# A change to a kernel

A Trainium2 kernel in raw Bass. Each change is traced through the code before it is run; then its result is given, and at the end why.

## The inputs

From the reference program:

~~~python
kernel_name = 'mk_conv_attn_hybrid_d4_conv_nchw1024_r4_160d8e'
~~~

The reference program's inputs, by name, type and shape:

~~~text
x: float32 [16, 256, 14, 14]
L0_conv_w1: float32 [64, 256, 1, 1]
L0_conv_b1: float32 [64]
L0_conv_g1: float32 [64]
L0_conv_be1: float32 [64]
L0_conv_w2: float32 [64, 64, 3, 3]
L0_conv_b2: float32 [64]
L0_conv_g2: float32 [64]
L0_conv_be2: float32 [64]
L0_conv_w3: float32 [256, 64, 1, 1]
L0_conv_b3: float32 [256]
L0_conv_g3: float32 [256]
L0_conv_be3: float32 [256]
L0_conv_residual_scale: float32 [1]
L1_conv_Wf: float32 [64, 256]
L1_conv_bf: float32 [64]
L1_conv_gf: float32 [64]
L1_conv_btf: float32 [64]
L1_conv_mf: float32 [64]
L1_conv_vf: float32 [64]
L1_conv_Wg: float32 [64, 256]
L1_conv_bg: float32 [64]
L1_conv_gg: float32 [64]
L1_conv_btg: float32 [64]
L1_conv_mg: float32 [64]
L1_conv_vg: float32 [64]
L1_conv_Wh: float32 [64, 256]
L1_conv_bh: float32 [64]
L1_conv_Wv: float32 [256, 64]
L1_conv_bv: float32 [256]
L2_attn_w_attn: float32 [256, 768]
L2_attn_b_attn: float32 [768]
L2_attn_w_proj: float32 [256, 256]
L2_attn_b_proj: float32 [256]
L2_ffn_norm_w: float32 [256]
L2_ffn_wq: float32 [256, 512]
L2_ffn_keys: float32 [8, 64, 2, 32]
L2_ffn_expert_down: float32 [4096, 256]
L2_ffn_expert_up: float32 [4096, 256]
L3_attn_Wq: float32 [256, 128]
L3_attn_Wk: float32 [256, 128]
L3_attn_Wv: float32 [256, 128]
L3_attn_Wout: float32 [128, 256]
L3_attn_bout: float32 [256]
L3_ffn_router_w: float32 [256, 8]
L3_ffn_w1: float32 [8, 256, 1024]
L3_ffn_b1: float32 [8, 1024]
L3_ffn_w2: float32 [8, 1024, 256]
L3_ffn_b2: float32 [8, 256]
~~~

## The kernel

This version passes the check below. Parts that the changes do not touch are left out, as marked.

~~~python
import concourse.bass as bass
from concourse import mybir
from contextlib import ExitStack
F32 = mybir.dt.float32
BF16 = mybir.dt.bfloat16
U32 = mybir.dt.uint32
ALU = mybir.AluOpType
ACT = mybir.ActivationFunctionType
LN_EXP = "natural_log_exp_and_others"
AX_X = mybir.AxisListType.X
LN_EPS, RMS_EPS = 1e-5, 1e-5
P = 128
B, C, HI, WI = 16, 256, 14, 14
HW = HI * WI
NT = B * HW
KC = C // P
TH = HW // 2
def wait(eng, semaphore, value):
    if isinstance(value, int) and value <= 0:
        return
    eng.wait_ge(semaphore, value)
# ... lines 22 to 26 left out
class Chain:
    def __init__(self, eng, semaphore):
        self.eng, self.sem = eng, semaphore
        self.base, self.k, self.start, self.per = 0, 0, 0, None
    def turn(self, n, units=1):
        if isinstance(n, int) and n == 0:
            self.start, self.k = self.k, 0
            self.base = self.start
        else:
            if self.per is None:
                self.per = self.k
            assert self.k == self.per and self.per % units == 0
            self.base, self.k = self.start + n * (self.per // units), 0
    def step(self, ins):
        ins.then_inc(self.sem, 1)
        self.k += 1
    def wait(self, but=0):
        self.eng.wait_ge(self.sem, self.base + self.k - but)
# ... lines 45 to 55 left out
    def sb(self, name, shape, dt=F32):
        return self.ctx.enter_context(self.nc.sbuf_tensor(f"{self.name}_{name}", shape, dt))
    def ps(self, name, shape=(P, 512), dt=F32):
        return self.ctx.enter_context(self.nc.psum_tensor(f"{self.name}_{name}_ps", list(shape), dt))
    def sem(self, name):
        s = self.nc.alloc_semaphore(f"{self.name}_{name}")
        self.sems.append(s)
        return s
# ... lines 64 to 67 left out
def constants(nc, S):
    ident = S.sb("ident", [P, P])
# ... lines 70 to 196 left out
def l0_conv(nc, x_dram, w, x, ident):
# ... lines 198 to 210 left out
    with Scope(nc, "l0") as S:
# ... lines 212 to 250 left out
        LOW, HIGH = slice(0, MID), slice(MID, P)
# ... lines 252 to 345 left out
        def _(act):
# ... lines 347 to 356 left out
            for j, c in enumerate(ORDER):
                dst = padded_rows(c)[LOW, :, 1:1 + HI, 1:1 + WI]
                nc.scalar.activation(dst, cps[c][LOW, 0:N].rearrange("p (b h w) -> p b h w", b=IPC, h=HI),
                                     ACT.Relu, scale=scale[LOW, 0:1], bias=shift[LOW, 0:1]).then_inc(padded_low, 1)
# ... lines 361 to 367 left out
            for c in range(NPAIR):
                nc.scalar.activation(y2[:, c, :].rearrange("p (r w) -> p r w", w=WI),
                                     cps[c][:, 0:IPC * NW].rearrange("p (r w) -> p r w", w=RW)[:, :, 0:WI],
                                     ACT.Relu, scale=scale[:, 1:2], bias=shift[:, 1:2]).then_inc(act2_done, 1)
            for i in range(HELD):
                act.wait_ge(conv3_done, i + 1)
                nc.scalar.activation(y3[:, i, :], bank3(i)[:, 0:N], ACT.Copy).then_inc(y3_out, 1)
            rstd_of(2, slice(2, 4), 4)
            for i, (c, k, h) in enumerate(TILES):
                act.wait_ge(sum_done, i + 1)
                nc.scalar.activation(x_tile(i), y3[:, i, :], ACT.Relu, bias=shift3[:, k:k + 1]).then_inc(res_done, 1)
            act.wait_ge(res_done, len(TILES))
        @block.vector
        def _(dve):
# ... lines 382 to 387 left out
            nc.vector.tensor_copy(w1t[:, :, :].rearrange("p k (d m) -> p k d m", d=2),
                                  cps[7][:, 0:KC * MID].rearrange("p (k m) -> p k m", k=KC).unsqueeze(2).broadcast_to([P, KC, 2, MID])).then_inc(w1_ready, 1)
# ... lines 390 to 415 left out
            affine(0, slice(0, 1), gam1, bet1).then_inc(aff_ready, 1)
# ... lines 417 to 433 left out
            nc.vector.tensor_tensor(mv[:, 1, 1:2], mv[:, 1, 1:2], dev[:, :], ALU.add).then_inc(var_ready, 1)
            centre(slice(1, 2), bias2, mv[:, 1:2, 0])
            affine(1, slice(1, 2), gam2, bet2).then_inc(aff_ready, 1)
# ... lines 437 to 452 left out
            nc.vector.tensor_scalar(shift3[:, :], shift[:, 2:4], rsc[:, 4:5], None, ALU.mult).then_inc(aff_ready, 1)
            dve.wait_ge(aff_ready, 3)
            for i, (c, k, h) in enumerate(TILES):
                src = y3[:, i, :] if i < HELD else bank3(i)[:, 0:N]
                nc.vector.scalar_tensor_tensor(y3[:, i, :], src, scale3[:, k:k + 1], x_tile(i), ALU.mult, ALU.add).then_inc(sum_done, 1)
def l1_attention(nc, x, expert_in, out_rows, w, ident):
# ... lines 459 to 461 left out
    with Scope(nc, "l1") as S:
# ... lines 463 to 487 left out
        w_in, consts, w_turned, w_ready = S.sem("w_in"), S.sem("consts"), S.sem("w_turned"), S.sem("w_ready")
# ... lines 489 to 508 left out
        def _(sp):
# ... lines 510 to 517 left out
            def body(n, p):
                wait(sp, h_done, n - 1)
                sp.dma_start(xi[p][:, :, :], image(x, n)).then_inc(xi_in[p], 16)
                for rows, width, top in ((expert_in, C + 2, 0), (out_rows, C, 1)):
                    sp.dma_start(rows[bass.ds(top + n * HW, HW), :].rearrange("(t q) d -> q t d", q=TH),
                                 blank[:, 0:width].unsqueeze(1).broadcast_to([TH, 2, width])).then_inc(blanked, 16)
# ... lines 524 to 531 left out
        def _(pe):
# ... lines 533 to 539 left out
            pe.wait_ge(w_ready, 1)
# ... lines 541 to 561 left out
            def turn(n, p):
                pe.wait_ge(pn_ready, n + 1)
                wait(pe, pt_ready, n - 1)
                for t in range(2):
                    for u in range(2):
                        mm = nc.tensor.transpose(pt_ps[p][0:TH, u * HW + t * TH:u * HW + (t + 1) * TH], pn[p][:, t, u * TH:(u + 1) * TH],
                                                 ident[0:TH, 0:TH])
                mm.then_inc(t_done, 1)
# ... lines 570 to 592 left out
        def _(act):
# ... lines 594 to 607 left out
            def mixed_out(n, p):
                act.wait_ge(h_done, n - p + 2)
                wait(act, z_done, n - 1)
                nc.scalar.activation(ht[p][:, :, :], h_ps[0:TH, 2 * p * MID:(2 * p + 2) * MID].rearrange("q (t m) -> q t m", t=2),
                                     ACT.Copy).then_inc(h_ready, 1)
# ... lines 613 to 615 left out
            def both(i, last):
# ... lines 617 to 627 left out
                for p in range(2):
# ... lines 629 to 631 left out
                    nc.scalar.activation(pt[p][:, :, :], pt_ps[p][0:TH, 0:2 * HW].rearrange("p (u t) -> p u t", u=2), ACT.Copy).then_inc(pt_ready, 1)
# ... lines 633 to 642 left out
        def _(dve):
            dve.wait_ge(w_turned, 1)
            nc.vector.tensor_copy(wt[:, :, :, :], a_ps[0][:, 0:KC * 3 * MID].rearrange("p (k j m) -> p k j m", k=KC, j=3))
            nc.vector.tensor_copy(wvt[:, :], a_ps[1][0:MID, 0:C]).then_inc(w_ready, 1)
            dve.wait_ge(w_in, 16 * N_W)
            dve.wait_ge(rstd_ready, 1)
            nc.vector.tensor_tensor(scale[:, :], col[:, :, 1], rstd[:, :], ALU.mult).then_inc(link_s, 1)
            nc.vector.tensor_tensor(tmp[:, :], col[:, :, 0], col[:, :, 3], ALU.subtract).then_inc(link_s, 1)
            dve.wait_ge(link_s, 2)
            nc.vector.tensor_tensor(tmp[:, :], tmp[:, :], scale[:, :], ALU.mult).then_inc(link_s, 1)
            dve.wait_ge(link_s, 3)
            nc.vector.tensor_tensor(shift[:, :], tmp[:, :], col[:, :, 2], ALU.add).then_inc(aff_ready, 1)
            def both(i):
                for p in range(2):
# ... lines 657 to 660 left out
                    nc.vector.tensor_scalar(nm[p][:, :], inv[p][:, :], -SCALE, None, ALU.mult).then_inc(max_done, 1)
# ... lines 662 to 678 left out
def attention(nc, name, x, mean_w, ident, heads, causal, q_scale, out_scale, load_w, w_out, b_qkv, b_out):
# ... lines 680 to 712 left out
    with Scope(nc, name) as S:
# ... lines 714 to 747 left out
        w_ready, b_done, b_ready = S.sem("w_ready"), S.sem("b_done"), S.sem("b_ready")
# ... lines 749 to 772 left out
        def _(sp):
# ... lines 774 to 792 left out
            for n in range(-LEAD_A, B):
# ... lines 794 to 800 left out
                if a < B:
# ... lines 802 to 808 left out
                    for s, (dst, loads) in enumerate(((stq[a % NB], q_loads), (stk[a % NB], k_loads))):
                        sp.wait_ge(dumped[p][s], 16 * (a // 2 + 1))
                        for g0, g1, j0, j1 in loads:
# ... lines 812 to 814 left out
                            sp.dma_start(dst[g0 * D:g1 * D, :, :].rearrange("r h t -> r (h t)"), src).then_inc(stacked[a % NB], 16)
# ... lines 816 to 818 left out
        def _(pool):
            def add_halves(i):
                wait(pool, mean_done, i - 1)
                xi = image(x, i)
                nc.gpsimd.tensor_tensor(xs[i % 2][:, :], xi[:, 0, :], xi[:, 1, :], ALU.add).then_inc(summed, 1)
            def add_squares(i):
                pool.wait_ge(squared, i + 1)
                wait(pool, var_done, i)
                nc.gpsimd.tensor_tensor(ss[:, :], sq[:, 0, :], sq[:, 1, :], ALU.add).then_inc(sq_summed, 1)
# ... lines 828 to 832 left out
            def constants_in():
                nc.gpsimd.tensor_copy(ident_b[:, :], ident[0:TH, 0:TH]).then_inc(consts, 1)
# ... lines 835 to 863 left out
        def _(pe):
# ... lines 865 to 894 left out
            def turn_max(n):
# ... lines 896 to 898 left out
                nc.tensor.transpose(io_ps[1][0:2 * heads, 0:TH], mx[n % 2][:, :, :].rearrange("p h t -> p (h t)"),
                                    ident[0:TH, 0:TH]).then_inc(m_turned, 1)
# ... lines 901 to 957 left out
            for n in range(-LEAD_N, B + 1):
                i_n, a, s = n + LEAD_N, n + LEAD_A, n + LEAD_S
                if n == -LEAD_A:
                    pe.wait_ge(w_in, 16 * n_w)
                    pe.wait_ge(w_ready, 2)
# ... lines 963 to 973 left out
                if n == 0:
                    pe.wait_ge(filled, 2 * NB)
                    if b_qkv is not None:
                        pe.wait_ge(b_ready, 1)
# ... lines 978 to 1004 left out
        def _(act):
# ... lines 1006 to 1016 left out
            def projected(a, s):
# ... lines 1018 to 1020 left out
                if b_qkv is None:
                    nc.scalar.activation(full[s][:, :], io_ps[s][:, 0:MT * HW], ACT.Copy, scale=scale).then_inc(full_ready[s], 1)
# ... lines 1023 to 1055 left out
            ins.then_inc(w_ready, 1)
# ... lines 1057 to 1082 left out
        def _(dve):
            chain = Chain(dve, own)
            def centre(i):
                dve.wait_ge(mean_done, i + 1)
                wait(dve, v_done, i - 1)
                nc.vector.tensor_tensor(xn[i % 2][:, :, :], image(x, i), ln_ps[:, 0:HW].unsqueeze(1).broadcast_to([P, KC, HW]),
                                        ALU.subtract).then_inc(centred, 1)
            def scale(i):
                dve.wait_ge(rstd_ready, i + 1)
                nc.vector.tensor_tensor(xn[i % 2][:, :, :], xn[i % 2][:, :, :], rstd[:, :].unsqueeze(1).broadcast_to([P, KC, HW]),
                                        ALU.mult).then_inc(normed, 1)
# ... lines 1094 to 1100 left out
            def cut_rest(a, s):
# ... lines 1102 to 1104 left out
                nc.vector.tensor_tensor(pieces[s][:, 2, :], rest[s][:, :], pieces[s][:, 1, :], ALU.subtract).then_inc(cut[s], 1)
            def cut_max(n):
# ... lines 1107 to 1112 left out
                nc.vector.scalar_tensor_tensor(mrow[n % 2][:, 1, :], top, -1.0, mrow[n % 2][:, 0, :], ALU.mult, ALU.subtract).then_inc(m_cut, 1)
# ... lines 1114 to 1121 left out
            def normalize(n, b):
# ... lines 1123 to 1125 left out
                nc.vector.scalar_tensor_tensor(o[n % 2][:, b, :], o_ps[:, 0:HW], out_scale, rinv[e % 2][:, :], ALU.mult, ALU.mult).then_inc(o_ready, 1)
            def add_out(n):
                dve.wait_ge(proj_done, n + 1)
                for k in range(KC):
                    ins = nc.vector.scalar_tensor_tensor(image(x, n)[:, k, :], io_ps[1][:, k * HW:(k + 1) * HW], bo[:, k:k + 1],
                                                         image(x, n)[:, k, :], ALU.add, ALU.add)
                ins.then_inc(x_done, 1)
# ... lines 1133 to 1137 left out
            ins.then_inc(w_ready, 1)
            for n in range(-LEAD_N, B + 1):
                i_n, a, s = n + LEAD_N, n + LEAD_A, n + LEAD_S
                if n == -1:
                    dve.wait_ge(c_in, 16 * n_c)
                    if b_qkv is not None:
                        dve.wait_ge(b_done, 1)
                        nc.vector.scalar_tensor_tensor(bo[:, :], o_ps[:, 0:KC], out_scale, bo[:, :], ALU.mult, ALU.add).then_inc(b_ready, 1)
                        dve.wait_ge(b_ready, 1)
# ... lines 1147 to 1186 left out
def peer_ffn(nc, x, xn_dram, mean_w, w, ident):
    NH, NK, DK, TOP = 8, 64, 32, 16
    G16 = 2 * NH
    NP = NH * TOP
    TT = 128
    NTILE = 2
    CT = NTILE * TT
    NCHUNK = NT // CT
    HH, PP = NTILE * NH, NTILE * NP
    J = 32
    HT = TT // 2
    NHB = 2 * NTILE
    GT = HT // 4
    R = 4
# ... lines 1201 to 1205 left out
    with Scope(nc, "peer") as S:
# ... lines 1207 to 1209 left out
        oh_a = [S.sb(f"oh_a{p}", [P, HT, P], BF16) for p in range(2)]
        oh_h = [S.sb(f"oh_h{p}", [P, HT, J], BF16) for p in range(2)]
        oh_l = [S.sb(f"oh_l{p}", [P, HT, J], BF16) for p in range(2)]
# ... lines 1213 to 1220 left out
        v16, i16 = S.sb("v16", [TT, NTILE * G16, TOP]), S.sb("i16", [TT, NTILE * G16, TOP], U32)
        cv = sc[0]
        starts_b, ranks_b = S.sb("starts_b", [TT, TOP, TOP], BF16), S.sb("ranks_b", [TT, TOP, TOP], BF16)
        flat = [oh_a[p][0:TT, :, :].rearrange("t r k -> t (r k)") for p in range(2)]
        sel = [flat[p][:, 0:TOP * PP].rearrange("t (a k) -> t a k", a=TOP) for p in range(2)]
        def behind(p, word, words, dt):
            o = TOP * PP + 2 * word
            return flat[p][:, o:o + 2 * words].bitcast(dt)
        t1, t2, t3 = (behind(0, i * PP, PP, F32) for i in range(3))
        bits, col = behind(0, 3 * PP, PP, U32), behind(0, 4 * PP, PP, U32)
        pos_b, col_b = behind(0, 5 * PP, PP // 2, BF16), behind(0, 5 * PP + PP // 2, PP // 2, BF16)
        f16 = behind(0, 6 * PP, PP, F32).rearrange("t (h a) -> t h a", a=TOP)
        p16 = behind(0, 7 * PP, PP, U32).rearrange("t (h a) -> t h a", a=TOP)
# ... lines 1234 to 1240 stand in the diff
        sim_ps = [S.ps(f"sim{p}") for p in range(2)]
        tr_ps, out_ps = S.ps("tr"), S.ps("out")
        w_in, d_in, w_turned = S.sem("w_in"), S.sem("d_in"), S.sem("w_turned")
# ... lines 1244 to 1257 stand in the diff
        xn = up[:, :, :].rearrange("p j d -> p (j d)")[:, 0:KC * NT].rearrange("p (k t) -> p k t", k=KC)
        room = dt[:, :, :, :].rearrange("p k j e -> p (k j e)")
        def spot(o, n=1):
            return room[:, o * N:(o + n) * N]
        sq = [spot(2 * p, 2).rearrange("p (k t) -> p k t", k=KC) for p in range(2)]
        xs, ss, lnv, rs = ([spot(4 + 2 * i + p) for p in range(2)] for i in range(4))
        eps_col, nw = room[:, 12 * N:12 * N + 1], room[:, 12 * N + 1:12 * N + 1 + KC]
        mean_ps, var_ps = x_ps[0:2], x_ps[2:4]
        summed, mean_ready, centred, squared = S.sem("summed"), S.sem("mean_ready"), S.sem("centred"), S.sem("squared")
        sq_summed, var_ready, ln_ready, rs_ready = S.sem("sq_summed"), S.sem("var_ready"), S.sem("ln_ready"), S.sem("rs_ready")
        normed, stored, nw_loaded, eps_set = S.sem("normed"), S.sem("stored"), S.sem("nw_loaded"), S.sem("eps_set")
# ... lines 1269 to 1275 stand in the diff
            return dram.rearrange("(i h j) d -> h i j d", h=2, j=J)[h]
        def chunks(eng, chunk):
            for p in range(2):
                chunk(p, p, CT, CT)
            with eng.Fori(1, NCHUNK // 2 - 1) as i:
                for p in range(2):
                    chunk(2 * i + p, p, CT, CT)
            for p in range(2):
                chunk(NCHUNK - 2 + p, p, CT, CT if p == 0 else REST)
            chunk(NCHUNK, 0, REST, 0)
        def tile_rows(tokens):
            return [min(TT, tokens - t0) for t0 in range(0, tokens, TT)]
        @block.sync
        def _(sp):
# ... lines 1290 to 1306 left out
            for p in range(2):
                sp.dma_start(xc[p][:, :, :], xn_dram[:, :, p * CT:(p + 1) * CT].rearrange("k p t -> p k t")).then_inc(xc_in[p], 16)
# ... lines 1309 to 1315 left out
            def body(i):
                for p in range(2):
                    n = 2 * i + p
                    sp.wait_ge(h_done, NPAIR * (n + 1))
                    sp.dma_start(xc[p][:, :, :], xn_dram[:, :, bass.ds((n + 2) * CT, CT)].rearrange("k p t -> p k t")).then_inc(xc_in[p], 16)
            steps(sp, NCHUNK // 2 - 1, body)
            sp.wait_ge(h_done, NPAIR * (NCHUNK - 1))
            sp.dma_start(xc[0][:, :, 0:REST], xn_dram[:, :, NCHUNK * CT:NT].rearrange("k p t -> p k t")).then_inc(xc_in[0], 16)
        @block.gpsimd
        def _(pool):
# ... lines 1326 to 1332 left out
            def candidates(n, t):
                pool.wait_ge(halves_done, NTILE * n + t + 1)
# ... lines 1335 to 1337 left out
                for a0, na, nb in CAND:
# ... lines 1339 to 1344 left out
                    else:
                        out = out.rearrange("t h (a b) -> t h a b", a=na)
                        v1 = v1.unsqueeze(3).broadcast_to([TT, NH, na, nb])
                        v2 = v2.unsqueeze(2).broadcast_to([TT, NH, na, nb])
                    nc.gpsimd.tensor_tensor(out, v1, v2, ALU.add).then_inc(cand_ready, 1)
                    o += na * nb
            def index_steps(n):
                nc.gpsimd.tensor_copy(i16f, i16[:, :, :]).then_inc(i16_copied, 1)
                pool.wait_ge(i16_copied, n + 1)
                for half in range(2):
                    entries = i16f.rearrange("t (h w) a -> t w a h", w=2)[:, half, :, :]
                    nc.gpsimd.tensor_tensor(step16[:, half, 1:TOP, :], entries[:, 1:TOP, :], entries[:, 0:TOP - 1, :],
                                            ALU.subtract).then_inc(steps_ready, 1)
                    nc.gpsimd.tensor_copy(step16[:, half, 0, :], entries[:, 0, :]).then_inc(steps_ready, 1)
            def weigh(n, jp, cols):
# ... lines 1360 to 1368 stand in the diff
                for jp in range(NPAIR):
                    weigh(n, jp, now)
                    if jp in tables:
# ... lines 1372 to 1377 stand in the diff
            def mean(n):
                pe.wait_ge(summed, n + 1)
                wait(pe, centred, n - 1)
                nc.tensor.matmul(mean_ps[n % 2][:, 0:N], mean_w[:, :], xs[n % 2], start=True, stop=True).then_inc(mean_ready, 1)
            def variance(n):
# ... lines 1383 to 1385 left out
            def queries(n, p, cols):
                if isinstance(n, int) and n == 0:
                    pe.wait_ge(normed, 1)
                    source = xn
                else:
# ... lines 1391 to 1396 stand in the diff
                                              source[:, k, 0:cols], start=(k == 0), stop=(k == KC - 1))
                mm.then_inc(q_done, 1)
            def scores(n, t, rows):
                pe.wait_ge(q_ready, n + 1)
                if t > 0:
                    pe.wait_ge(sim_ready, NTILE * n + t)
                for m in range(4):
                    mm = nc.tensor.matmul(sim_ps[m // 2][0:rows, (m % 2) * 4 * NK:(m % 2 + 1) * 4 * NK], qt[:, m, t * TT:t * TT + rows],
                                          keys_b[:, m, :], start=True, stop=True)
                mm.then_inc(sim_done, 1)
            def hidden(n, p, cols):
                for jp in range(NPAIR):
                    b = jp % 4
                    if jp < 4:
                        pe.wait_ge(m_copied, 4 * NHB * n + 4 * (cols // HT) - 3 + jp)
                    else:
                        pe.wait_ge(gelu_done, NPAIR * n + jp - 3)
                    for jj in range(2):
                        for k in range(KC):
# ... lines 1416 to 1428 stand in the diff
                    if hb == 0:
                        wait(pe, gelu_done, NPAIR * n - 3 + q)
                    else:
                        pe.wait_ge(m_copied, 4 * NHB * n + 4 * (hb - 1) + q + 1)
                    for i in range(GT):
                        t = q * GT + i
                        nc.tensor.matmul(x_ps[q][:, i * J:(i + 1) * J], oh_a[hb % 2][:, t, :], oh_h[hb % 2][:, t, :], start=True, stop=False)
                        mm = nc.tensor.matmul(x_ps[q][:, i * J:(i + 1) * J], oh_a[hb % 2][:, t, :], oh_l[hb % 2][:, t, :], start=False, stop=True)
                    mm.then_inc(m_done, 1)
            def experts_out(n, cols, next_rows):
                wait(pe, x_done, n)
                for m in range(KC):
                    for j in range(J):
                        if m == 0 and j % 2 == 0:
# ... lines 1443 to 1452 stand in the diff
            mm.then_inc(w_turned, 1)
            for n in range(2):
                mean(n)
            for n in range(NLN):
                variance(n)
                if n + 2 < NLN:
                    mean(n + 2)
                if n == 1:
                    queries(0, 0, CT)
                if n == 3:
                    pe.wait_ge(keys_ready, 1)
                    scores(0, 0, TT)
# ... lines 1465 to 1468 left out
            for s in range(J // JS):
                pe.wait_ge(d_in, 32 * (s + 1))
                for r in range(4):
# ... lines 1472 to 1474 left out
                    for jj in range(2):
                        for k in range(KC):
                            j = 2 * r + jj
                            mm = nc.tensor.transpose(x_ps[i % 4][:, (2 * jj + k) * P:(2 * jj + k + 1) * P],
                                                     stage[s % 2][:, j * C + k * P:j * C + (k + 1) * P], ident[:, :])
# ... lines 1480 to 1487 stand in the diff
                    scatter(n, hb)
                    if hb == 0 and then > 0:
                        queries(n + 1, 1 - p, then)
                    if 0 < hb <= len(next_rows):
                        scores(n + 1, hb - 1, next_rows[hb - 1])
                hidden(n, p, now)
                experts_out(n, now, next_rows)
            chunks(pe, chunk)
        @block.scalar
        def _(act):
# ... lines 1498 to 1514 left out
            def score_out(n, t, rows):
                act.wait_ge(sim_done, NTILE * n + t + 1)
                for b in range(2):
                    ins = nc.scalar.activation(sc[t][0:rows, 8 * b:8 * b + 8, :], sim_ps[b][0:rows, :].rearrange("p (g k) -> p g k", g=8), ACT.Copy)
                ins.then_inc(sim_ready, 1)
# ... lines 1520 to 1532 left out
            for i in range(16):
                act.wait_ge(w_turned, i + 2)
                nc.scalar.activation(dt[:, :, 2 * i:2 * i + 2, :].rearrange("p k j e -> p j k e"),
                                     x_ps[i % 4][:, :].rearrange("p (j k e) -> p j k e", j=2, k=KC), ACT.Copy).then_inc(w_out, 1)
            def scattered(n, hb):
                for q in range(4):
                    act.wait_ge(m_done, 4 * NHB * n + 4 * hb + q + 1)
                    ts = slice(hb * HT + q * GT, hb * HT + (q + 1) * GT)
                    nc.scalar.activation(g[:, :, ts], x_ps[q][:, 0:GT * J].rearrange("p (t j) -> p j t", j=J), ACT.Copy).then_inc(m_copied, 1)
            def hidden_out(n, cols):
                for jp in range(NPAIR):
                    act.wait_ge(h_done, NPAIR * n + jp + 1)
# ... lines 1545 to 1560 stand in the diff
                for hb in range(now // HT):
                    scattered(n, hb)
                    if hb == 0 and then > 0:
                        wait(act, g_done, NPAIR * n)
                        query_out(n + 1, then)
# ... lines 1566 to 1573 stand in the diff
            def add_halves(n):
                wait(dve, mean_ready, n - 1)
                xt = tok(x, n)
                nc.vector.tensor_tensor(xs[n % 2], xt[:, 0, :], xt[:, 1, :], ALU.add).then_inc(summed, 1)
            def centre(n):
                dve.wait_ge(mean_ready, n + 1)
                nc.vector.tensor_tensor(tok(xn, n), tok(x, n), mean_ps[n % 2][:, 0:N].unsqueeze(1).broadcast_to([P, KC, N]),
                                        ALU.subtract).then_inc(centred, 1)
            def add_squares(n):
                dve.wait_ge(squared, n + 1)
                wait(dve, var_ready, n - 1)
                nc.vector.tensor_tensor(ss[n % 2], sq[n % 2][:, 0, :], sq[n % 2][:, 1, :], ALU.add).then_inc(sq_summed, 1)
# ... lines 1586 to 1661 left out
            def top_halves(n, t, rows):
                dve.wait_ge(sim_ready, NTILE * n + t + 1)
                nc.vector.memset(pad[:, 1 + t:2 + t], 0.0)
                groups = slice(t * G16, (t + 1) * G16)
                top16(v16[0:rows, groups, :], i16[0:rows, groups, :], [sc[t][0:rows, q, :] for q in range(G16)])
                chain.wait()
                nc.vector.memset(pad[:, 3 + t:4 + t], 0.0).then_inc(halves_done, 1)
            def make_codes(n, tiles):
                rows = tiles[0]
                chain.wait()
                wait(dve, m_done, 4 * NHB * n)
                for t in range(len(tiles)):
                    dve.wait_ge(cand_ready, len(CAND) * (NTILE * n + t + 1))
# ... lines 1675 to 1687 stand in the diff
                chain.step(nc.vector.tensor_scalar(t2, pos_b, 40.0, -4.0, ALU.is_ge, ALU.mult))
                chain.step(nc.vector.tensor_scalar(t3, pos_b, 56.0, -3.0, ALU.is_ge, ALU.mult))
                reached(0, pos_b, starts_b)
                chain.wait(but=1)
                chain.step(nc.vector.tensor_tensor(t1, t1, t2, ALU.add))
# ... lines 1693 to 1696 left out
                chain.step(nc.vector.scalar_tensor_tensor(bits, t1, 15.0, t3, ALU.add, ALU.add))
# ... lines 1698 to 1710 left out
                fold(0, 1, i1)
                chain.wait(but=1)
                times_steps(1)
                for size in (H, H // 2, H // 4, 1):
                    chain.wait()
                    fold(1, size, i2)
                chain.wait()
# ... lines 1718 to 1747 stand in the diff
                nc.vector.tensor_tensor(xs, xs, out_ps[:, 0:KC * CT].rearrange("p (k t) -> p k t", k=KC)[:, :, 0:cols], ALU.add).then_inc(x_done, 1)
            for t in range(NTILE):
                top_halves(0, t, TT)
            make_codes(0, tile_rows(CT))
            def chunk(n, p, now, then):
# ... lines 1753 to 1766 stand in the diff
                    make_codes(n + 1, tile_rows(then))
            chunks(dve, chunk)
            add_out(NCHUNK, REST)
def moe_ffn(nc, x, expert_in, out_rows, y_dram, mean_w, w, ident):
    E, F = 8, 1024
# ... lines 1772 to 1782 left out
    with Scope(nc, "moe") as S:
# ... lines 1784 to 1788 left out
        rows = S.sb("rows", [P, NTILES, CW])
# ... lines 1790 to 1795 left out
        before = [S.sb(f"before{p}", [P, PAD + NTILES, E]) for p in range(2)]
# ... lines 1797 to 1810 left out
        bank = [S.ps(f"b{q}") for q in range(8)]
# ... lines 1812 to 1820 left out
        scored, turned, own, var_ready = S.sem("scored"), S.sem("turned"), S.sem("own"), S.sem("var_ready")
# ... lines 1822 to 1901 left out
        def _(pe):
# ... lines 1903 to 1907 left out
            nc.tensor.transpose(bank[5][:, E * KF:E * KF + E * KC], b2_rows[:, :], ident[0:E * KC, 0:E * KC]).then_inc(b1_turned, 1)
            for g in range(NG):
# ... lines 1910 to 1914 left out
                for j in group(g):
# ... lines 1916 to 1918 left out
                    mm.then_inc(turned, 1)
# ... lines 1920 to 1986 left out
        def _(act):
# ... lines 1988 to 1990 left out
            nc.scalar.activation(b2[:, :], bank[5][:, E * KF:E * KF + E * KC], ACT.Copy).then_inc(b1_ready, 1)
# ... lines 1992 to 2010 left out
            def experts(i, last):
                for p in range(2):
                    e = 2 * i + p
                    wait(act, y_done, KC * (e - 1))
                    for f in range(KF):
                        act.wait_ge(h_done, KF * e + f + 1)
                        nc.scalar.activation(h[p][:, f, :], a_ps[f % 4][:, 0:CAP], ACT.Relu, bias=b1[:, bass.ds(e * KF + f, 1)]).then_inc(h_ready, 1)
# ... lines 2018 to 2025 left out
        def _(dve):
# ... lines 2027 to 2033 left out
            nc.vector.tensor_tensor(centred[:, :, :], router[:, :, :], col_mean[:, :].unsqueeze(1).broadcast_to([P, KC, E]),
                                    ALU.subtract).then_inc(router_ready, 1)
# ... lines 2036 to 2038 left out
            def spread(g):
                js = group(g)
                for j in js:
                    dve.wait_ge(turned, min(j // 2 * 2 + 2, NTILES))
                    chain.step(nc.vector.bn_stats(stats[:, j, :], row_ps(j)))
                chain.wait()
                for j in js:
                    ins = nc.vector.bn_aggr(mv[:, j, :], stats[:, j:j + 1, :])
                ins.then_inc(var_ready, 1)
            def shifts(g):
# ... lines 2049 to 2051 left out
                nc.vector.scalar_tensor_tensor(shift[:, a:b], mv[:, a:b, 0], -1.0, rs[:, a:b], ALU.mult, ALU.mult).then_inc(shift_ready, 1)
# ... lines 2053 to 2060 left out
            nc.vector.tensor_tensor(dist[:, :, :], logits, each(best), ALU.subtract).then_inc(dist_ready, 1)
# ... lines 2062 to 2077 left out
            nc.vector.tensor_tensor(dist[:, :, :], dist[:, :, :], each(rs), ALU.mult).then_inc(dist_ready, 1)
# ... lines 2079 to 2108 left out
            def slots_out(e, p):
                for s in range(4):
                    dve.wait_ge(y_turned, 2 * e + s // 2 + 1)
                    nc.vector.tensor_scalar(y[p][:, s, :], t_ps[s // 2][0:ST, (s % 2) * C:(s % 2 + 1) * C], gates[p][:, s:s + 1], None,
                                            ALU.mult).then_inc(y_ready, 1)
            def experts(i):
                for p in range(2):
# ... lines 2116 to 2118 left out
                    nc.vector.scalar_tensor_tensor(token_f[:, :], ein[p][:, :, C], 0.0, vacant[:, bass.ds(e, 1), :].rearrange("p o s -> p (o s)"),
                                                   ALU.is_equal, ALU.mult).then_inc(token_step, 1)
                    dve.wait_ge(token_step, 2 * e + 1)
                    nc.vector.tensor_tensor(token_f[:, :], token_f[:, :], ein[p][:, :, C], ALU.add).then_inc(token_step, 1)
# ... lines 2123 to 2128 left out
                    for k in range(KC):
                        dve.wait_ge(y_done, KC * e + k + 1)
                        wait(dve, y_turned, 2 * e)
                        nc.vector.tensor_scalar(yt[:, k, :], y_ps[k][:, 0:CAP], b2[:, bass.ds(e * KC + k, 1)], None, ALU.add).then_inc(yt_ready, 1)
# ... lines 2133 to 2140 left out
def network(nc, w, y_dram):
    with Scope(nc, "net") as S:
        ident, mean_w = constants(nc, S)
# ... lines 2144 to 2174 left out
~~~

## The check

Each version is built for the chip and then run in the instruction-level simulator with its race detector on. The run must end, and the outputs must be finite and agree with the reference within bounds. A version can fail by a data race, a semaphore race, a deadlock, NaN or inf, wrong values, a read of memory that it has not written, or a refusal by the build. The simulator fills memory that was never written with NaN and refuses most reads of bytes that still belong to an earlier tile.

## Change 1, to the kernel above

~~~diff
--- before.py
+++ after.py
@@ -1234,7 +1234,9 @@
         i16f = behind(1, 0, 2 * PP, F32).rearrange("t (g a) -> t g a", a=TOP)
         step16 = behind(1, 2 * PP, PP, BF16).rearrange("t (w a h) -> t w a h", w=2, a=TOP)
         i1, i2 = t2, t3
-        codes = behind(1, 3 * PP, 3 * PP, F32).rearrange("t (s k) -> t s k", s=3)
+        codes = behind(1, 3 * PP, 2 * PP, F32).rearrange("t (s k) -> t s k", s=2)
+        w_all, w_high, w_low = (behind(1, (5 + i) * PP, PP, F32) for i in range(3))
+        w_rounded = behind(1, 7 * PP, PP // 2, BF16)
         a_t, b_t = S.sb("a_t", [P, CT, R], BF16), S.sb("b_t", [P, CT, R], BF16)
         wh_t, wl_t = S.sb("wh_t", [P, CT, R], BF16), S.sb("wl_t", [P, CT, R], BF16)
         x_ps = [S.ps(f"x{p}") for p in range(4)]
@@ -1244,14 +1246,16 @@
         w_out = S.sem("w_out")
         xc_in = [S.sem(f"xc_in{p}") for p in range(2)]
         q_done, q_ready, sim_done, sim_ready = S.sem("q_done"), S.sem("q_ready"), S.sem("sim_done"), S.sem("sim_ready")
-        codes_ready, tr_done, tr_ready, wl_ready = S.sem("codes_ready"), S.sem("tr_done"), S.sem("tr_ready"), S.sem("wl_ready")
+        codes_ready, tr_done, a_ready, b_ready = S.sem("codes_ready"), S.sem("tr_done"), S.sem("a_ready"), S.sem("b_ready")
+        found, rounded, w_split, low_made, w_tr_done, w_ready = (
+            S.sem(name) for name in ("found", "rounded", "w_split", "low_made", "w_tr_done", "w_ready"))
         oh_ready, h_done, gelu_done, m_done, g_done = S.sem("oh_ready"), S.sem("h_done"), S.sem("gelu_done"), S.sem("m_done"), S.sem("g_done")
         m_copied = S.sem("m_copied")
         halves_done, cand_ready = S.sem("halves_done"), S.sem("cand_ready")
         i16_copied, steps_ready = S.sem("i16_copied"), S.sem("steps_ready")
         out_done, x_done, own, keys_ready = S.sem("out_done"), S.sem("x_done"), S.sem("own"), S.sem("keys_ready")
         iota_done = S.sem("iota_done")
-        pad = S.sb("pad", [1, 1 + 3 * NTILE])
+        pad = S.sb("pad", [1, 2 + 3 * NTILE])
         block = S.block()
         N = 392
         NLN = NT // N
@@ -1269,7 +1273,7 @@
         def tok(t, n):
             return t[:, :, n * N:(n + 1) * N]
         NPAIR = J // 2
-        TURN_AT = J // 2
+        WEIGHTS_AT, TURN_AT = (0, J - 1), (1, J // 2 - 1)
         JS = 8
         stage = [g[:, 0:10, :].rearrange("p j t -> p (j t)")[:, 0:JS * C], g[:, 10:20, :].rearrange("p j t -> p (j t)")[:, 0:JS * C]]
         def by_halves(dram, h):
@@ -1360,9 +1364,13 @@
                 pool.wait_ge(gelu_done, NPAIR * n + jp + 1)
                 pair = g[:, 2 * jp:2 * jp + 2, 0:cols]
                 nc.gpsimd.tensor_tensor(pair, pair, act_out[jp % 2][:, :, 0:cols], ALU.mult).then_inc(g_done, 1)
+            def low_parts(n):
+                pool.wait_ge(w_split, n + 1)
+                nc.gpsimd.tensor_tensor(w_low, w_all, w_high, ALU.subtract).then_inc(low_made, 1)
             for t in range(NTILE):
                 candidates(0, t)
             index_steps(0)
+            low_parts(0)
             def chunk(n, p, now, then):
                 tables = dict(zip((5, 11), range(len(tile_rows(then)))))
                 pool.wait_ge(m_copied, 4 * NHB * n + 4 * (now // HT))
@@ -1372,6 +1380,7 @@
                         candidates(n + 1, tables[jp])
                 if then > 0:
                     index_steps(n + 1)
+                    low_parts(n + 1)
             chunks(pool, chunk)
         @block.tensor
         def _(pe):
@@ -1391,6 +1400,8 @@
                     pe.wait_ge(xc_in[p], 8 * (n - p) + 16)
                     source = xc[p]
                 wait(pe, sim_ready, NTILE * n)
+                wait(pe, w_ready, n)
+                wait(pe, a_ready, NTILE * (n))
                 for m in range(4):
                     for k in range(KC):
                         mm = nc.tensor.matmul(sim_ps[m // 2][:, (m % 2) * CT:(m % 2) * CT + cols], wq[:, k, m * P:(m + 1) * P],
@@ -1416,13 +1427,22 @@
                             mm = nc.tensor.matmul(x_ps[b][:, jj * CT:jj * CT + cols], dt[:, k, 2 * jp + jj, :], xc[p][:, k, 0:cols],
                                                   start=(k == 0), stop=(k == KC - 1))
                     mm.then_inc(h_done, 1)
-            def turn(n, t, rows):
-                pe.wait_ge(codes_ready, n + 1)
-                wait(pe, tr_ready, NTILE * n + t)
-                wait(pe, wl_ready, NTILE * n + t)
-                for s in range(3):
-                    mm = nc.tensor.transpose(tr_ps[:, s * TT:s * TT + rows], codes[0:rows, s, t * NP:(t + 1) * NP], ident[0:rows, 0:rows])
-                mm.then_inc(tr_done, 1)
+            def turn_weights(n, tiles):
+                pe.wait_ge(low_made, n + 1)
+                pe.wait_ge(sim_ready, NTILE * n + len(tiles))
+                for s, source in enumerate((w_high, w_low)):
+                    for t, rows in enumerate(tiles):
+                        mm = nc.tensor.transpose(sim_ps[0][:, (s * NTILE + t) * TT:(s * NTILE + t) * TT + rows],
+                                                 source[0:rows, t * NP:(t + 1) * NP], ident[0:rows, 0:rows])
+                mm.then_inc(w_tr_done, 1)
+            def turn(n, tiles):
+                wait(pe, b_ready, NTILE * n)
+                wait(pe, sim_ready, NTILE * n + len(tiles))
+                for s, bank in ((1, tr_ps), (0, sim_ps[1])):
+                    pe.wait_ge(codes_ready, 2 * n + 2 - s)
+                    for t, rows in enumerate(tiles):
+                        nc.tensor.transpose(bank[:, t * TT:t * TT + rows], codes[0:rows, s, t * NP:(t + 1) * NP],
+                                            ident[0:rows, 0:rows]).then_inc(tr_done, 1)
             def scatter(n, hb):
                 pe.wait_ge(oh_ready, NHB * n + hb + 1)
                 for q in range(4):
@@ -1443,10 +1463,12 @@
                             pe.wait_ge(g_done, NPAIR * n + j // 2 + 1)
                         mm = nc.tensor.matmul(out_ps[:, m * CT:m * CT + cols], up[:, j, m * P:(m + 1) * P], g[:, j, 0:cols],
                                               start=(j == 0), stop=(j == J - 1))
-                        if m == KC - 1 and j == TURN_AT:
-                            for t, rows in enumerate(next_rows):
-                                turn(n + 1, t, rows)
-                mm.then_inc(out_done, 1)
+                        if m == KC - 1 and j == J - 1:
+                            mm.then_inc(out_done, 1)
+                        if (m, j) == WEIGHTS_AT and next_rows:
+                            turn_weights(n + 1, next_rows)
+                        if (m, j) == TURN_AT and next_rows:
+                            turn(n + 1, next_rows)
             pe.wait_ge(w_in, 16 * 2)
             for m in range(4):
                 mm = nc.tensor.transpose(tr_ps[:, m * NK:(m + 1) * NK], keys_n[:, m * P:(m + 1) * P], ident[0:NK, 0:NK])
@@ -1480,8 +1502,8 @@
                     mm.then_inc(w_turned, 1)
             pe.wait_ge(w_out, 16)
             pe.wait_ge(w_in, 16 * 4)
-            for t in range(NTILE):
-                turn(0, t, TT)
+            turn_weights(0, [TT] * NTILE)
+            turn(0, [TT] * NTILE)
             def chunk(n, p, now, then):
                 next_rows = tile_rows(then)
                 for hb in range(now // HT):
@@ -1545,16 +1567,29 @@
                     wait(act, g_done, NPAIR * n + jp - 1)
                     nc.scalar.activation(act_out[jp % 2][:, :, 0:cols], x_ps[jp % 4][:, 0:2 * CT].rearrange("p (j t) -> p j t", j=2)[:, :, 0:cols],
                                          ACT.Gelu).then_inc(gelu_done, 1)
-            def turned(n, t, rows):
-                act.wait_ge(tr_done, NTILE * n + t + 1)
-                ts = slice(t * TT, t * TT + rows)
-                if t == 0:
-                    wait(act, oh_ready, NHB * n)
-                for dst, c in ((wh_t, 2), (a_t, 0), (b_t, 1)):
-                    ins = nc.scalar.activation(dst[:, ts, :], tr_ps[:, c * TT:c * TT + rows].unsqueeze(2).broadcast_to([P, rows, R]), ACT.Copy)
-                ins.then_inc(tr_ready, 1)
-            for t in range(NTILE):
-                turned(0, t, TT)
+            def split_weights(n):
+                act.wait_ge(found, n + 1)
+                fv = f16.rearrange("t h k -> t (h k)")
+                nc.scalar.activation(w_rounded, fv, ACT.Relu).then_inc(rounded, 1)
+                nc.scalar.activation(w_all, fv, ACT.Relu)
+                act.wait_ge(rounded, n + 1)
+                nc.scalar.activation(w_high, w_rounded, ACT.Copy).then_inc(w_split, 1)
+            def weights_out(n, cols):
+                act.wait_ge(w_tr_done, n + 1)
+                wait(act, oh_ready, NHB * n)
+                for s, dst in enumerate((wh_t, wl_t)):
+                    ins = nc.scalar.activation(dst[:, 0:cols, :], sim_ps[0][:, s * CT:s * CT + cols].unsqueeze(2).broadcast_to([P, cols, R]), ACT.Copy)
+                ins.then_inc(w_ready, 1)
+            def turned(n, tiles):
+                for t, rows in enumerate(tiles):
+                    ts = slice(t * TT, t * TT + rows)
+                    for i, (dst, bank, ready) in enumerate(((b_t, tr_ps, b_ready), (a_t, sim_ps[1], a_ready))):
+                        act.wait_ge(tr_done, 2 * NTILE * n + (i + 1) * len(tiles))
+                        nc.scalar.activation(dst[:, ts, :], bank[:, t * TT:t * TT + rows].unsqueeze(2).broadcast_to([P, rows, R]),
+                                             ACT.Copy).then_inc(ready, 1)
+            split_weights(0)
+            weights_out(0, CT)
+            turned(0, [TT] * NTILE)
             def chunk(n, p, now, then):
                 next_rows = tile_rows(then)
                 wait(act, out_done, n)
@@ -1566,8 +1601,10 @@
                     if 0 < hb <= len(next_rows):
                         score_out(n + 1, hb - 1, next_rows[hb - 1])
                 hidden_out(n, now)
-                for t, rows in enumerate(next_rows):
-                    turned(n + 1, t, rows)
+                if then > 0:
+                    split_weights(n + 1)
+                    weights_out(n + 1, then)
+                turned(n + 1, next_rows)
             chunks(act, chunk)
         @block.vector
         def _(dve):
@@ -1675,13 +1712,12 @@
                     nc.vector.memset(pad[:, 5 + t:6 + t], 0.0)
                     hs = slice(t * NH, (t + 1) * NH)
                     top16(f16[0:rows, hs, :], p16[0:rows, hs, :], [cv[0:rows, h, :] for h in range(t * NH, (t + 1) * NH)])
-                fv = f16.rearrange("t h k -> t (h k)")
                 pv = p16.rearrange("t h k -> t k h")
                 def by_rank(m):
                     return m.rearrange("t (k h) -> t k h", h=HH)
                 chain.wait()
-                wait(dve, tr_done, NTILE * n)
-                chain.step(nc.vector.tensor_scalar(codes[:, 2, :], fv, 0.0, None, ALU.max))
+                nc.vector.memset(pad[:, 7:8], 0.0).then_inc(found, 1)
+                wait(dve, tr_done, 2 * NTILE * n)
                 chain.step(nc.vector.tensor_copy(by_rank(pos_b), pv))
                 chain.wait()
                 chain.step(nc.vector.tensor_scalar(t1, pos_b, 16.0, -8.0, ALU.is_ge, ALU.mult))
@@ -1718,30 +1754,28 @@
                 chain.step(nc.vector.tensor_scalar(t1, i2, 32.0, 64.0, ALU.is_ge, ALU.mult))
                 chain.wait()
                 row, column = (codes[:, c, :].rearrange("t (h k) -> t k h", k=TOP) for c in range(2))
-                nc.vector.tensor_tensor(row, by_rank(t1), by_rank(i1), ALU.add)
                 nc.vector.scalar_tensor_tensor(column, by_rank(t1), -0.5, by_rank(i2), ALU.mult, ALU.add).then_inc(codes_ready, 1)
-            def low_weights(n, t, rows):
-                dve.wait_ge(tr_ready, NTILE * n + t + 1)
-                ts = slice(t * TT, t * TT + rows)
-                nc.vector.tensor_tensor(wl_t[:, ts, :], tr_ps[:, 2 * TT:2 * TT + rows].unsqueeze(2).broadcast_to([P, rows, R]),
-                                        wh_t[:, ts, :], ALU.subtract).then_inc(wl_ready, 1)
+                nc.vector.tensor_tensor(row, by_rank(t1), by_rank(i1), ALU.add).then_inc(codes_ready, 1)
             def one_hots(n, hb):
                 q = hb % 2
                 wait(dve, m_done, 16 * n + 4 * (hb - 1))
-                if hb % 2 == 0:
-                    dve.wait_ge(wl_ready, NTILE * n + hb // 2 + 1)
                 ts = slice(hb * HT, (hb + 1) * HT)
                 def spread(v, columns):
                     return v[:, ts, :].unsqueeze(2).broadcast_to([P, HT, columns // R, R])
                 def number(columns):
                     return iota_f[:, 0:columns].rearrange("p (r s) -> p r s", s=R).unsqueeze(1).broadcast_to([P, HT, columns // R, R])
-                def view(m):
-                    return m[:, :, :].rearrange("p t (r s) -> p t r s", s=R)
-                nc.vector.tensor_tensor(view(oh_a[q]), spread(a_t, P), number(P), ALU.is_equal)
-                chain.step(nc.vector.tensor_tensor(view(oh_l[q]), spread(b_t, J), number(J), ALU.is_equal))
+                def view(m, columns):
+                    return m[:, :, 0:columns].rearrange("p t (r s) -> p t r s", s=R)
+                if hb % 2 == 0:
+                    dve.wait_ge(b_ready, NTILE * n + hb // 2 + 1)
+                chain.step(nc.vector.tensor_tensor(view(oh_l[q], J), spread(b_t, J), number(J), ALU.is_equal))
+                if hb % 2 == 0:
+                    dve.wait_ge(a_ready, NTILE * n + hb // 2 + 1)
+                nc.vector.tensor_tensor(view(oh_a[q], P), spread(a_t, P), number(P), ALU.is_equal)
+                dve.wait_ge(w_ready, n + 1)
                 chain.wait()
-                nc.vector.tensor_tensor(view(oh_h[q]), view(oh_l[q]), spread(wh_t, J), ALU.mult)
-                nc.vector.tensor_tensor(view(oh_l[q]), view(oh_l[q]), spread(wl_t, J), ALU.mult).then_inc(oh_ready, 1)
+                nc.vector.tensor_tensor(view(oh_h[q], J), view(oh_l[q], J), spread(wh_t, J), ALU.mult)
+                nc.vector.tensor_tensor(view(oh_l[q], J), view(oh_l[q], J), spread(wl_t, J), ALU.mult).then_inc(oh_ready, 1)
             def add_out(n, cols):
                 dve.wait_ge(out_done, n + 1)
                 xs = x[:, :, bass.ds(n * CT, cols)]
@@ -1753,14 +1787,12 @@
                 if p == 0 and now == CT:
                     chain.turn(n, 2)
                 tiles, n_hb = tile_rows(now), now // HT
-                low_weights(n, 0, tiles[0])
-                one_hots(n, 0)
-                if len(tiles) > 1:
-                    low_weights(n, 1, tiles[1])
-                if not (isinstance(n, int) and n == 0):
-                    add_out(n - 1, CT)
-                for hb in range(1, n_hb):
+                for hb in range(n_hb):
+                    if hb == 1:
+                        dve.wait_ge(tr_done, 2 * NTILE * n + 2 * len(tiles))
                     one_hots(n, hb)
+                    if hb == min(2, n_hb - 1) and not (isinstance(n, int) and n == 0):
+                        add_out(n - 1, CT)
                 if then > 0:
                     for t, rows in enumerate(tile_rows(then)):
                         top_halves(n + 1, t, rows)
~~~

### Trace

1. Hunks in order.
 - `codes` shrinks to two slots (words 3PP..5PP of `flat[1]`, the memory of `oh_a[1]`). `w_all`, `w_high` and `w_low` take slots 5, 6 and 7, and `w_rounded` lies over half of slot 7.
 - Semaphores: `tr_ready` and `wl_ready` go; `a_ready`, `b_ready`, `found`, `rounded`, `w_split`, `low_made`, `w_tr_done` and `w_ready` come. `pad` goes from 7 to 8 columns. `WEIGHTS_AT` and `TURN_AT` are points (m, j).
 - GpSimd gains `low_parts`.
 - TensorE: `queries` gains two waits; `turn_weights` writes `sim_ps[0]`; `turn` writes `tr_ps` and `sim_ps[1]`; `out_done` moves into the loop.
 - ScalarE: `split_weights`, `weights_out`, and a new `turned`.
 - VectorE: `found`, two `codes_ready` increments, `low_weights` removed, `one_hots` reordered, `add_out(n - 1)` moved behind the third one-hot.

2. Sizes. PP = 256, CT = 256, NCHUNK = 12, REST = 64, NHB = 4. `flat[1]` has 64*128 = 8192 bf16. `behind` starts at 4096, leaving 2048 words = 8 PP. `w_low` ends at 8 PP exactly. `w_rounded` is 128 words, 256 bf16, inside slot 7. `pad[:, 7:8]` fits 8 columns, and the growth is 4 bytes. `turn_weights` reaches column (1*2+1)*128+128 = 512, one full bank.

3. Does `w_low` overwrite `w_rounded` while it is read? `w_high` is made from `w_rounded` and carries `.then_inc(w_split, 1)`. GpSimd writes `w_low` after `pool.wait_ge(w_split, n + 1)`. The `w_all` write has no increment, but it stands before `w_high` on ScalarE's queue, which the Trainium skill's PSUM page calls strict FIFO, and the increment on `w_high` covers it as last-instruction increments do elsewhere in this kernel. The read of `w_rounded` waits for `rounded`. GpSimd subtracts fp32 from SBUF only, which is legal. The overlap is ordered.

4. Who else holds slots 5 to 7? They are `oh_a[1]`, which TensorE reads in `scatter(n, 1)` and `scatter(n, 3)` and VectorE writes at hb = 1 and 3. For n+1, ScalarE writes after `found` reaches n+2. VectorE increments that in `make_codes(n + 1)`, after `wait(dve, m_done, 4 * NHB * n)` with n+1, so every scatter of chunk n is over. In the other direction, `one_hots(n, 1)` rewrites them. Before that, at hb = 0, VectorE met `w_ready` n+1, which follows `w_tr_done`, `low_made` and `w_split`. `codes` is closed by `dve.wait_ge(tr_done, 2 * NTILE * n + 2 * len(tiles))` at hb == 1: for n = 0 this is 4, and `turn` increments 2*2 = 4.

5. `f16` lies in `oh_a[0]`, and ScalarE now reads it. The new order writes `oh_a[0]` at hb = 0 before the `w_ready` wait. Could that beat ScalarE's read? The write follows `a_ready` >= 2n+1. On ScalarE `split_weights(n)`, `weights_out(n)` and `turned(n)` run in that order, and `weights_out` itself stood behind `w_tr_done`, which needs `w_split`. By `a_ready` the reads of `f16` are over. The earlier `oh_l[0]` write is a separate tensor, guarded by m_done 16n-4, which is scatter (n-1, 2), the last user of buffer 0.

6. `sim_ps`. `turn_weights(n+1)` waits for `sim_ready` 2(n+1)+len, so both score reads are over; in the prologue that is 2. `weights_out` reads bank 0 after `w_tr_done`. Meanwhile TensorE writes only `tr_ps`, `sim_ps[1]`, `out_ps` or the x banks, until `queries(n+2)` writes both sim banks. `queries` called with n waits for `w_ready` n and `a_ready` 2n, thus for all readers of chunk n-1. `scores` waits for `q_ready`. Transposes overwrite, and no open accumulation lives in these banks. No two engines meet in one bank here.

7. `tr_ps` and the codes. `turn` goes s = 1 to `tr_ps` first and waits `codes_ready` 2n+1; s = 0 goes to `sim_ps[1]` and waits 2n+2. VectorE writes `column` (slot 1) with the first increment and `row` (slot 0) with the second. ScalarE maps `tr_ps` to `b_t` at 4n+2 and `sim_ps[1]` to `a_t` at 4n+4, matching the old slots 0 to a, 1 to b. For REST, n = 12: two increments, waits 49 and 50. Reuse of `tr_ps` waits for `b_ready` 2n; that covers all reads. Next `codes` writes wait for `tr_done` 4n.

8. Write-after-read on `wh_t`, `wl_t`, `a_t`, `b_t`: `weights_out(n+1)` waits for `oh_ready` 4(n+1), the last increment of all four one-hots of chunk n, and `turned` follows on the same queue. VectorE reads b and a after counts 2n+hb//2+1, and the weights after `w_ready` n+1. For REST: 25, 25, 13, each supplied once. `weights_out(12)` reads cols 64 at 0 and 256, precisely where the transposes wrote.

9. Does the removed `codes[:, 2, :]` step upset the chain? `Chain.turn` measures `per` over the first two chunks, and each pair before n = 10 steps alike; nothing asserts after n = 10. `chain.wait(but=1)` counts back from the newest step, so its meaning stays. In `one_hots`, `oh_l` is stepped, and `chain.wait()` precedes both multiplications. `found` follows `chain.wait()`, so `f16` has landed.

10. Deadlock? At (0, 31) of `experts_out(n)`, TensorE waits for `low_made` n+2. GpSimd gets there after all `weigh` of chunk n, the candidates and `index_steps(n + 1)`. ScalarE needs `found`; VectorE needs `m_done` of chunk n, scores and candidates, and `tr_done` 4(n+1) from turns already issued. None needs the remaining TensorE work. At (1, 15) TensorE waits for codes, which VectorE makes without TensorE. The next chunk: VectorE's hb = 1 wait needs `turn(n+1)`, already issued. `add_out(n - 1)` after hb = 2 needs `out_done` n, issued before scatter(n, 0). `experts_out(n)` needs `x_done` n, given by that `add_out`, and `one_hots(n, 3)` comes after it. For REST, min(2, 0) = 0 puts `add_out(11)` after hb 0. Chunk 12 has `next_rows` empty, so no turns. No cycle appears.

11. Values. The relu replaces max with 0; `w_high` is the bf16 rounding and `w_low` the fp32 remainder, later bf16, the old split. In the REST chunk, unwritten rows and slots of `f16` hold one-hot bytes, which are written and finite, and only rows 0:64 of the first tile are transposed. For chunk 0 all of `f16` is written. Relu is a filler function in every table set by the skill's ScalarE page, so no missing entry follows from `Gelu`.

12. `out_done` now rides on the matmul at m = 1, j = 31, the same last instruction as before. `found`, `rounded`, `w_split`, `low_made` and the rest each have one incrementing engine, and their waits match counts in order.

13. Weighing: no fault was found. The riskiest new access is the write of `oh_a[0]` over `f16` before the `w_ready` wait, closed by `dve.wait_ge(a_ready, NTILE * n + hb // 2 + 1)` together with ScalarE's order. The rest of the risk lies in lines left out, such as the prologue. The forecast is a pass.

Verdict before the run: it passes the check (chance of passing: 88 in 100).

### Result

The version passed the check. It also gave the right result on a Trainium2 chip.

## Why change 1 passed

A near version failed with a data race:

~~~text
PsumBankConflict: PSUM bank conflict (core 0): Activation READ(peer_tr_ps) and the earlier PE WRITE(peer_tr_ps) both use PSUM bank 6, partitions 0-31, and nothing orders them: the earlier instruction is PE instruction #3043 and engine Activation is only synchronized with PE instructions through #3040.
Prior Instruction I-7951 :  PE Matmult wait:S[peer_codes_ready]>=2 out=[dt.float32@peer_tr_ps_set+256:[[512, 128], [1, 128]]] in=[dt.float32@net_ident_set:[[128, 128], [1, 128]], dt.float32@peer_oh_a1_set+2944:[[4096, 128], [1, 128]]] start_tensor_calc=True stop_tensor_calc=True is_transpose=True tile_size=(128, 128) tile_position=(0, 0)  update:S[peer_tr_done]++1
[cut]
~~~

From that version to this one:

~~~diff
--- before.py
+++ after.py
@@ -1402,4 +1402,5 @@
                 wait(pe, sim_ready, NTILE * n)
                 wait(pe, w_ready, n)
+                wait(pe, a_ready, NTILE * (n))
                 for m in range(4):
                     for k in range(KC):
@@ -1436,10 +1437,11 @@
                 mm.then_inc(w_tr_done, 1)
             def turn(n, tiles):
-                wait(pe, a_ready, NTILE * n)
-                for t, rows in enumerate(tiles):
-                    for s in (1, 0):
-                        pe.wait_ge(codes_ready, 2 * n + 2 - s)
-                        nc.tensor.transpose(tr_ps[:, (2 * t + s) * TT:(2 * t + s) * TT + rows],
-                                            codes[0:rows, s, t * NP:(t + 1) * NP], ident[0:rows, 0:rows]).then_inc(tr_done, 1)
+                wait(pe, b_ready, NTILE * n)
+                wait(pe, sim_ready, NTILE * n + len(tiles))
+                for s, bank in ((1, tr_ps), (0, sim_ps[1])):
+                    pe.wait_ge(codes_ready, 2 * n + 2 - s)
+                    for t, rows in enumerate(tiles):
+                        nc.tensor.transpose(bank[:, t * TT:t * TT + rows], codes[0:rows, s, t * NP:(t + 1) * NP],
+                                            ident[0:rows, 0:rows]).then_inc(tr_done, 1)
             def scatter(n, hb):
                 pe.wait_ge(oh_ready, NHB * n + hb + 1)
@@ -1582,7 +1584,7 @@
                 for t, rows in enumerate(tiles):
                     ts = slice(t * TT, t * TT + rows)
-                    for i, (dst, c, ready) in enumerate(((b_t, 1, b_ready), (a_t, 0, a_ready))):
-                        act.wait_ge(tr_done, 2 * NTILE * n + 2 * t + i + 1)
-                        nc.scalar.activation(dst[:, ts, :], tr_ps[:, (2 * t + c) * TT:(2 * t + c) * TT + rows].unsqueeze(2).broadcast_to([P, rows, R]),
+                    for i, (dst, bank, ready) in enumerate(((b_t, tr_ps, b_ready), (a_t, sim_ps[1], a_ready))):
+                        act.wait_ge(tr_done, 2 * NTILE * n + (i + 1) * len(tiles))
+                        nc.scalar.activation(dst[:, ts, :], bank[:, t * TT:t * TT + rows].unsqueeze(2).broadcast_to([P, rows, R]),
                                              ACT.Copy).then_inc(ready, 1)
             split_weights(0)
~~~

The place that could most easily have broken is the PSUM bank that ScalarE reads while TensorE still transposes into it. The passing version keeps one code per bank, `for s, bank in ((1, tr_ps), (0, sim_ps[1])):`, and `turned` waits `2 * NTILE * n + (i + 1) * len(tiles)`. For n = 0 that is `tr_done` 2 before any `tr_ps` read and 4 before any `sim_ps[1]` read, so every write to the bank has finished.

The near version put all four transposes in `tr_ps` and waited `2 * NTILE * n + 2 * t + i + 1`, so the first read needed only 1. The message names PE #3043, writing at +256: (2t + s) * 128 with t = 1, s = 0, the fourth transpose. Activation was synchronized only through #3040, likely the first. Columns were disjoint, but the bank was the same; the rule, in the message and on the skill's PSUM page, goes by bank and 32-partition quadrant.

Reusing `sim_ps[1]` has two more guards: `wait(pe, sim_ready, NTILE * n + len(tiles))` before `turn` overwrites scores, which repeats the wait that `turn_weights` already made earlier on the same queue, and the one that is needed here, `wait(pe, a_ready, NTILE * (n))` before `queries` overwrites codes. `wait(pe, b_ready, NTILE * n)` guards the reuse of `tr_ps`.

The trace in hindsight. The forecast was right. Step 7 decides it with `tr_done` counts 4n+2 and 4n+4, recounted as both transposes of each bank; step 6 adds the `w_ready` and `a_ready` waits. But step 7 does not say why a count per tile would fail, and step 13 ranks `oh_a[0]` over `f16` as riskiest, so the bank conflict was closed without being put as a question. Step 3 lets the increment on `w_high` cover the unmarked `w_all` write by queue order alone; step 9 leans on left-out lines of `top16` and the chain. The check and the chip run showed no failure from either.

To carry over. When a change makes an engine start reading PSUM after part of a group of transposes, check that the wait counts every TensorE write still to come into that bank and quadrant, even to other columns, or that such a write itself waits for the read; and when a bank is reused, check the waits both before its new writes and before its next owner.
